# A change to a kernel

A Trainium2 kernel in raw Bass. Each change is traced through the code before it is run; then its result is given, and at the end why.

## The inputs

From the reference program:

~~~python
kernel_name = 'mk_prb_d2_jaxref_r8_a19ec6'
~~~

The reference program's inputs, by name, type and shape:

~~~text
L0_attn_qz: float32 [8, 512, 128]
L0_attn_ternary_factor_u: float32 [1024, 128]
L0_attn_ternary_factor_v: float32 [1024, 128]
L0_ffn_Wr: float32 [8, 128]
L0_ffn_Wqkv: float32 [8, 128, 384]
L0_ffn_Wo: float32 [8, 128, 128]
L1_attn_Wq: float32 [128, 64]
L1_attn_Wk: float32 [128, 64]
L1_attn_Wv: float32 [128, 64]
L1_attn_Wo: float32 [64, 128]
L1_attn_UL0: float32 [4, 4]
L1_attn_UL1: float32 [8, 8]
L1_attn_UL2: float32 [16, 8]
L1_attn_UL3: float32 [32, 8]
L1_attn_VR0: float32 [4, 4]
L1_attn_VR1: float32 [8, 8]
L1_attn_VR2: float32 [16, 8]
L1_attn_VR3: float32 [32, 8]
L1_attn_UR0: float32 [4, 4]
L1_attn_UR1: float32 [8, 8]
L1_attn_UR2: float32 [16, 8]
L1_attn_UR3: float32 [32, 8]
L1_attn_VL0: float32 [4, 4]
L1_attn_VL1: float32 [8, 8]
L1_attn_VL2: float32 [16, 8]
L1_attn_VL3: float32 [32, 8]
L1_ffn_w_gate: int32 [384, 128]
L1_ffn_w_up: int32 [384, 128]
L1_ffn_w_down: int32 [128, 384]
~~~

## The kernel

This version passes the check below. Parts that the changes do not touch are left out, as marked.

~~~python
from contextlib import ExitStack
import concourse.bass as bass
import numpy as np
from concourse import mybir
F32 = mybir.dt.float32
F32R = mybir.dt.float32r
I32 = mybir.dt.int32
ALU = mybir.AluOpType
ACT = mybir.ActivationFunctionType
AX = mybir.AxisListType
P = 128
B, T, D = 8, 512, 128
TB = T // P
EPS = 1e-5
C, R = 16, 64
PAIRS = C // 2
FACTOR_SCALE = 0.03125
E, KSEL = 8, 64
NROT = 64
EW = 3 * P + 2 * NROT + P
MASKED = -3.0e38
NPICK = 2 + 2 * E
DH, LEAF = 64, 4
LEVELS = [(4, 4, 8), (8, 8, 4), (16, 8, 2), (32, 8, 1)]
NF = 7
ROUNDS = 6
HIDDEN = 384
HC = HIDDEN // P
W_SCALE = 1.0 / 127.0
UNITS = 2 * TB
F_BANKS = 3
TH_SLOTS = 4
L1_STEPS = [("norm", 0), ("k", 0), ("q", 0), ("v", 0)]
for _f in range(NF):
    L1_STEPS += [("B", _f), ("A", _f), ("C", _f)] + ([("D", _f)] if _f >= 2 else [])
for _h in range(HC):
    L1_STEPS += [("gate", _h), ("up", _h)]
L1_STEPS += [("den", 0), ("down", 0)]
NL = len(L1_STEPS)
STEP_AT = {s: n for n, s in enumerate(L1_STEPS)}
BY_ACT = ("norm", "v", "B")
N_ACT = sum(kind in BY_ACT for kind, _ in L1_STEPS)
N_DVE = NL - N_ACT
def emptied_before(step):
    own = step[0] in BY_ACT
    return sum((kind in BY_ACT) == own for kind, _ in L1_STEPS[:STEP_AT[step] + 1])
L1_STATS_SLOT, L1_ROWS_SLOT = 2, 4
L1_SLOTS = [6, 8, 10, 13] + [n for n in range(15, 8 * 8) if n % 8 not in (3, 4)]
def round_of(kind, f):
    if f < 2:
        return 0, f
    return f - 1, 0 if kind == "C" else 1
def prep_index(g, k):
    return k - 1 if isinstance(g, int) and g < 0 else g * 5 + 3 + k
def build(nc, io):
    ctx = ExitStack()
    with ctx:
        def sb(name, shape, dt=F32):
            return ctx.enter_context(nc.sbuf_tensor(name, shape, dt))
        def sem(name):
            return ctx.enter_context(nc.semaphore(name))
        bank = [ctx.enter_context(nc.psum_tensor(f"bank{n}", [P, 512], F32)) for n in range(8)]
        f_bank = bank[0:F_BANKS]
        o_bank = bank[3:5]
        prep_bank, l1_bank, y_bank = bank[5], bank[6], bank[7]
        last_banks = [l1_bank] + bank[0:6]
        x_all = sb("x_all", [P, B, TB, D])
        xn1T = sb("xn1T", [P, B + 1, T])
        ident = sb("ident", [P, P])
        ones = sb("ones", [P, 512])
        uT_w, vT_w = sb("uT_w", [P, C * R]), sb("vT_w", [P, C * R])
        u_w, v_w = sb("u_w", [P, PAIRS, D]), sb("v_w", [P, PAIRS, D])
        kk_w, qq_w, vv_w = sb("kk_w", [P, P]), sb("qq_w", [P, P]), sb("vv_w", [P, P])
        wo2 = sb("wo2", [P, D])
        top_w, bot_w = sb("top_w", [P, ROUNDS, DH]), sb("bot_w", [P, ROUNDS, DH])
        zsel = sb("zsel", [P, 1])
        wg, wu = sb("wg", [P, HIDDEN]), sb("wu", [P, HIDDEN])
        wd = sb("wd", [P, HC, D])
        NA, NB_, ND = NF * P, NF * P, (NF - 2) * P
        e_str = sb("e_str", [P, NA + NB_ + ND], F32R)
        e_swp = sb("e_swp", [P, NA + NB_ + ND], F32R)
        E_AT = {"A": 0, "B": NA, "C": NA, "D": NA + NB_ - 2 * P}
        u_stk, v_stk, v_swp = (sb(n, [P, 2, 2, T], F32R) for n in ("u_stk", "v_stk", "v_swp"))
# ... lines 84 to 92 left out
        sums = sb("sums", [P, 2, 2])
        small = sb("small", [P, 8])
        def view(a, shape):
            if len(shape) == 2:
                return a.rearrange("p (a b) -> p a b", a=shape[0])
            if len(shape) == 3:
                return a.rearrange("p (a b c) -> p a b c", a=shape[0], b=shape[1])
            return a
        ARENA, UPPER = 15712, 5644
        arena = sb("arena", [P, ARENA])
        early = ExitStack()
        upper = early.enter_context(nc.sbuf_tensor("upper", [P, UPPER], F32))
        at, at_upper = [0], [0]
        def take(*shape):
            n = int(np.prod(shape))
            at[0] += n
            assert at[0] <= ARENA, at[0]
            return view(arena[:, at[0] - n:at[0]], shape)
        def take_upper(*shape):
            n = int(np.prod(shape))
            at_upper[0] += n
            assert at_upper[0] <= UPPER, at_upper[0]
            return view(upper[:, at_upper[0] - n:at_upper[0]], shape)
# ... lines 116 to 120 left out
        iota1 = take(KSEL)
        tokens = take(T)
        picks = take(B, (E // 2) * NPICK)
        iv_s = take(2, 2, E // 2)
        token_at = take(TB)
        causal = take(P)
        we, wo_e = take(2, EW - P), take(2, P)
        xg_s = take_upper(T)
        t2q, t2k = take_upper(T), take_upper(T)
        qf, kf = take_upper(T), take_upper(T)
        v_s, s1, ptT, avT = (take_upper(TB, P) for _ in range(4))
        y_s = take_upper(2, TB, P)
        nmax, rsum, rinv = take_upper(TB), take_upper(TB), take_upper(TB)
        at_upper[0] = 0
        wr_w = take_upper(E)
        lg = take_upper(T)
        xn_g = take_upper(2, TB, D)
        stats1 = take_upper(B, TB, 6)
        table = take_upper(TB, P)
        at[0] = E * B * KSEL
# ... lines 141 to 150 left out
        e_raw = take(NA + NB_ + ND)
        wi = take(3 * HIDDEN).bitcast(I32)
        at[0] = 0
        u_raw, v_raw = take(T), take(T)
        u_tok, v_tok = take(2, TB, P), take(2, TB, P)
        th = take(TH_SLOTS, T)
        o_s = [take(2, T), take(2, T)]
        xn2T, kmin, kexp, kf32, bs, bs6, ab, pre = (take(T) for _ in range(8))
        y_sb, gated = kmin, ab
        pc = [take(2, T), take(2, T)]
        tg = take(T)
        hid = take(HC, T)
        early.close()
        uv_hl = [sb(n, [P, 2, C * R], F32R) for n in ("u_hl", "v_hl")]
        gu_hl = [sb(n, [P, 2, HIDDEN], F32R) for n in ("gate_hl", "up_hl")]
        xn1_hl, xn2_hl = sel_r[:, 0:2], sel_r[:, 2:4]
        s_stage, s_const, s_x = sem("stage_loaded"), sem("consts_loaded"), [sem("x_half0_loaded"), sem("x_half1_loaded")]
        s_hi, s_parts = sem("weights_high"), sem("weight_parts_ready")
        s_x1, s_x2 = sem("xn1_parts_ready"), sem("xn2_parts_ready")
        s_prep_w, s_ones, s_powc = sem("weights_split"), sem("ones_set"), sem("powc_set")
# ... lines 171 to 180 left out
        s_qk_hi, s_xgs = sem("qk_passed_rows"), sem("picked_copied")
        s_selw, s_scat, s_ffn = (sem(n) for n in ("selT_ready", "scattered", "ffn_added"))
        s_chain = sem("dve_chain")
        s_prep_full, s_prep_free = sem("prep_bank_full"), sem("prep_bank_free")
        s_us, s_vs_rdy = sem("u_stack_ready"), sem("v_stack_ready")
        s_f, s_th, s_out, s_oe = sem("scores_full"), sem("tanh_done"), sem("unit_done"), sem("o_evacuated")
        s_lf, s_la, s_ld = sem("l1_bank_full"), sem("l1_emptied_by_act"), sem("l1_emptied_by_dve")
        def wait_emptied(engine, step, L):
            if step[0] in BY_ACT:
                engine.wait_ge(s_la, L * N_ACT + emptied_before(step))
            else:
                engine.wait_ge(s_ld, L * N_DVE + emptied_before(step))
        s_stats2, s_rstd2, s_xn2 = sem("l1_stats"), sem("l1_rstd"), sem("l1_xn")
        s_min, s_exp, s_stk, s_tanh = sem("l1_min"), sem("l1_exp"), sem("l1_stack"), sem("l1_tanh")
        s_y, s_ysb, s_yo, s_yfree = sem("l1_y"), sem("l1_y_copied"), sem("l1_y_out"), sem("l1_y_bank_free")
        s_st = sem("stored")
        consts = [(ident, io["ident"]), (uT_w, io["uT"]), (vT_w, io["vT"]),
                  (u_w, io["u"].rearrange("(j p) d -> p j d", p=P)), (v_w, io["v"].rearrange("(j p) d -> p j d", p=P)),
                  (kk_w, io["wk2"]), (qq_w, io["wq2"]), (vv_w, io["wv2"]), (wo2, io["wo2"]),
                  (top_w, io["top"]), (bot_w, io["bot"]), (zsel, io["zsel"])]
        phase_consts = [(wr_w, io["wrT"]), (table, io["table"].rearrange("(k p) c -> p k c", p=P)),
                        (causal, io["causal"]), (iota1, io["iota1"]),
                        (tokens, io["tokens"]), (token_at, io["token_at"])]
        wi_v = wi.rearrange("p (a b) -> p a b", a=3)
        def pairs(fori, body, tail=0):
# ... lines 206 to 208 left out
            for n in range(B - tail, B):
                body(n, n % 2)
        def lagged(fori, first, second):
            def both(n, par):
                first(n + 1, 1 - par)
                second(n, par)
            first(0, 0)
            for n in range(2):
                both(n, n)
            fori(1, B // 2 - 1, lambda m: [both(m * 2 + par, par) for par in range(2)])
            both(B - 2, 0)
            second(B - 1, 1)
        def fori_of(engine):
            def fori(lo, hi, body):
                with engine.Fori(lo, hi) as m:
                    body(m)
            return fori
        def later(n):
            return not (isinstance(n, int) and n < 2)
        def after_first(n):
            return not (isinstance(n, int) and n < 1)
        block = ctx.enter_context(nc.Block())
        @block.sync
        def _(sp):
# ... lines 233 to 243 left out
            def load_qkv(n, par):
                sp.wait_ge(s_vd, n + 1)
                sp.dma_start(we[:, par], io["we"][n + 2, :, 0:EW - P]).then_inc(s_we[par], 16)
            def load_wo(n, par):
                sp.wait_ge(s_yd, n + 1)
                sp.dma_start(wo_e[:, par], io["we"][n + 2, :, EW - P:EW]).then_inc(s_wo[par], 16)
            sp.wait_ge(s_prep_w, 1)
            def move_rows(n, ep, par):
                sp.wait_ge(s_ys, n + 1)
                for half in range(2):
                    sp.dma_start(y_all[64 * par:64 * par + 64].rearrange("p (q r) e d -> p q r e d", r=2)[:, :, half, ep, :],
                                 y_s[64 * half:64 * half + 64, par]).then_inc(s_ymv[par], 16)
# ... lines 256 to 268 left out
            with sp.Fori(0, B) as n:
                sp.wait_ge(s_ld, n * N_DVE + N_DVE)
                sp.dma_start(io["out"][n].rearrange("(k p) d -> p k d", p=P), x_all[:, n]).then_inc(s_st, 16)
            sp.wait_ge(s_st, 16 * B)
        @block.gpsimd
        def _(pool):
            pool.memset(powc[:], -0.5).then_inc(s_powc, 1)
            pool.memset(ones[:], 1.0).then_inc(s_ones, 1)
            pool.memset(xn1T[:, B, :], 0.0).then_inc(s_ones, 1)
            pool.dma_start(e_raw[:, 0:NA + NB_ + ND], io["e"]).then_inc(s_stage, 16)
            pool.dma_start(wi_v[:], io["wi"]).then_inc(s_stage, 16)
            pool.wait_ge(s_powc, 1)
            for h in range(2):
                half = slice(h * B // 2, (h + 1) * B // 2)
                pool.wait_ge(s_stats, h + 1)
                pool.tensor_tensor(rstd1[:, half], ve1[:, half], powc[:].unsqueeze(2).broadcast_to([P, B // 2, TB]), ALU.pow)\
                    .then_inc(s_rstd, 1)
            pool.wait_ge(s_stage, 32)
            pool.tensor_copy(e_str[:], e_raw[:]).then_inc(s_hi, 1)
            pool.wait_ge(s_hi, 1)
            pool.tensor_scalar(wg[:], wi_v[:, 0], W_SCALE, None, ALU.mult)
            pool.tensor_scalar(wu[:], wi_v[:, 1], W_SCALE, None, ALU.mult)
            pool.tensor_scalar(wd[:], wi_v[:, 2].rearrange("p (h d) -> p h d", h=HC), W_SCALE, None, ALU.mult).then_inc(s_hi, 1)
            pool.wait_ge(s_hi, 2)
            pool.tensor_copy(e_swp[64:128, :], e_raw[64:128, :]).then_inc(s_hi, 1)
            pool.wait_ge(s_hi, 3)
            pool.tensor_tensor(e_swp[0:64, :], e_raw[0:64, :], e_str[0:64, :], ALU.subtract).then_inc(s_hi, 1)
            pool.wait_ge(s_hi, 4)
            for lo, n in ((2 * P, NA), (NA + 2 * P, NA + NB_), (NA + NB_, NA + NB_ + ND)):
                ins = pool.tensor_tensor(e_str[64:128, lo:n], e_raw[64:128, lo:n], e_str[64:128, lo:n], ALU.subtract)
            ins.then_inc(s_prep_w, 1)
            pool.wait_ge(s_ymv[0], 16 * E)
            pool.wait_ge(s_ymv[1], 16 * E)
            whole = [(uT_w, uv_hl[0]), (vT_w, uv_hl[1]), (wg, gu_hl[0]), (wu, gu_hl[1])]
            for w, parts in whole:
                pool.tensor_copy(parts[:, 0], w[:]).then_inc(s_hi, 1)
            pool.wait_ge(s_hi, 4 + len(whole))
            for w, parts in whole:
                pool.tensor_tensor(parts[:, 1], w[:], parts[:, 0], ALU.subtract).then_inc(s_parts, 1)
            with pool.Fori(0, B) as n:
                pool.wait_ge(s_stats2, n + 1)
                pool.tensor_tensor(rstd_s[:], ve[:], powc[:].broadcast_to([P, TB]), ALU.pow).then_inc(s_rstd2, 1)
        @block.vector
        def _(dve):
            chain = [0, 0]
            def link(ins):
                ins.then_inc(s_chain, 1)
                chain[1] += 1
                dve.wait_ge(s_chain, chain[0] + chain[1])
            def carry():
                nc.vector.memset(idle[:], 0.0)
# ... lines 320 to 326 left out
            def variances(n, mv):
                carry()
                for k in range(TB):
                    ins = nc.vector.bn_stats(stats[:, k], x_all[:, n, k])
                link(ins)
                carry()
                for k in range(TB):
                    ins = nc.vector.bn_aggr(mv[:, k], stats[:, k])
                return ins
            def normalised(dst, n, mean, inv):
                for k in range(TB):
                    ins = nc.vector.tensor_scalar(dst[:, k], x_all[:, n, k], mean[:, k], inv[:, k],
                                                  ALU.subtract, ALU.mult)
                return ins
            def first_norm(n, par):
                nc.vector.tensor_copy(mr_s[:, par, 0], mv1[:, n, :, 0])
                link(nc.vector.tensor_copy(mr_s[:, par, 1], rstd1[:, n]))
                return normalised(xn_g[:, par], n, mr_s[:, par, 0].unsqueeze(2), mr_s[:, par, 1].unsqueeze(2))
# ... lines 345 to 356 left out
            def dve_fori(links):
                return lambda lo, hi, body: loop(lo, hi, links, body)
            dve.wait_ge(s_rstd, 2)
            def ln1(n, par):
                if later(n):
                    dve.wait_ge(s_xT, n - 1)
                first_norm(n, par).then_inc(s_xn, 1)
# ... lines 364 to 404 left out
            def expert(n, par, m):
# ... lines 406 to 425 left out
                link(nc.vector.tensor_reduce(nmax[:], s1[:], AX.X, ALU.max))
                nc.vector.tensor_scalar(nmax[:], nmax[:], -1.0, None, ALU.mult).then_inc(s_sm, 1)
                if after_first(n):
                    expert_rows(n - 1, 1 - par, m if par else m - 1)
# ... lines 430 to 436 left out
            def split(raw, stk, par):
                nc.vector.tensor_copy(stk[0:64, par, 0], raw[0:64])
                link(nc.vector.tensor_copy(stk[64:128, par, 1], raw[64:128]))
                nc.vector.tensor_tensor(stk[64:128, par, 0], raw[0:64], stk[0:64, par, 0], ALU.subtract)
                return nc.vector.tensor_tensor(stk[0:64, par, 1], raw[64:128], stk[64:128, par, 1], ALU.subtract)
            def prep_u(g, q, par):
                dve.wait_ge(s_prep_free, prep_index(g, 1) + 1)
                if q is not None:
                    dve.wait_ge(s_f, (q - 1) * 16)
                split(u_raw, u_stk, par).then_inc(s_us, 1)
            def prep_v(g, par):
                dve.wait_ge(s_prep_free, prep_index(g, 2) + 1)
                link(split(v_raw, v_stk, par))
                nc.vector.tensor_copy(v_swp[0:64, par], v_stk[64:128, par])
                nc.vector.tensor_copy(v_swp[64:128, par], v_stk[0:64, par]).then_inc(s_vs_rdy, 1)
            def add_g(i, j):
                g = i * 8 + j
                dve.wait_ge(s_prep_full, prep_index(g, 0) + 1)
                nb = i if j else i - 1
                nc.vector.scalar_tensor_tensor(x_all[:, nb], prep_bank[:].rearrange("p (k d) -> p k d", k=TB),
                                               0.5 * FACTOR_SCALE ** 2, x_all[:, nb], ALU.mult, ALU.add).then_inc(s_prep_free, 1)
            def evac_o(g, j, o, k):
                dve.wait_ge(s_out, g * 8 + 4 * (o + 1))
                if k is not None:
                    dve.wait_ge(s_prep_full, k)
                nc.vector.tensor_scalar(o_s[j % 2][:, o], o_bank[o][:], sums[:, o, j % 2:j % 2 + 1], None, ALU.add)\
                  .then_inc(s_oe, 1)
            def split2(src, stk):
                link(nc.vector.tensor_copy(stk[:], src[:]))
                nc.vector.tensor_tensor(stk[64:128], src[64:128], stk[64:128], ALU.subtract).then_inc(s_stk, 1)
            def l1_statistics(L):
                link(variances(L, mv_s))
                nc.vector.tensor_scalar(ve[:], mv_s[:, :, 1], EPS, None, ALU.add).then_inc(s_stats2, 1)
            def l1_rows(L):
                dve.wait_ge(s_rstd2, L + 1)
                normalised(xn_s, L, mv_s[:, :, 0:1], rstd_s[:].unsqueeze(2)).then_inc(s_xn2, 1)
            def l1(step, L, banks):
                kind, f = step
                s, bk = L * NL + STEP_AT[step], banks[STEP_AT[step] % len(banks)]
                if kind == "norm":
                    pass
                elif kind in ("k", "q"):
                    nth = L * 2 + (1 if kind == "k" else 2)
                    if kind == "k":
                        wait_emptied(dve, ("norm", 0), L)
                        nc.vector.tensor_tensor(xn2_hl[:, 1], xn2T[:], xn2_hl[:, 0], ALU.subtract).then_inc(s_x2, 1)
                    dve.wait_ge(s_lf, s + 1)
                    nc.vector.tensor_scalar(kmin[:], bk[:], 0.0, None, ALU.min).then_inc(s_min, 1)
                    dve.wait_ge(s_exp, nth)
                    nc.vector.scalar_tensor_tensor(kf32[:], bk[:], 0.0, kexp[:], ALU.max, ALU.add).then_inc(s_ld, 1)
                    wait_emptied(dve, step, L)
                    split2(kf32, k_stk if kind == "k" else q_stk)
                elif kind == "v":
                    wait_emptied(dve, step, L)
                    split2(kf32, vl_stk)
                elif kind == "A":
                    dve.wait_ge(s_lf, s + 1)
                    wait_emptied(dve, ("B", f), L)
                    nc.vector.tensor_tensor(ab[:], bk[:], (bs6 if f == NF - 1 else bs)[:], ALU.mult).then_inc(s_ld, 1)
                    wait_emptied(dve, step, L)
                    link(nc.vector.tensor_tensor_scan(pre[:], ones[:], ab[:], 0.0, ALU.mult, ALU.add))
                elif kind in "CD":
                    r, half = round_of(kind, f)
                    dve.wait_ge(s_lf, s + 1)
                    if kind == "C" and f != 1:
                        dve.wait_ge(s_y, L * ROUNDS + max(r - 1, 0))
                    nc.vector.tensor_tensor(pc[half][:, r % 2], bk[:], pre[:], ALU.mult).then_inc(s_ld, 1)
                elif kind == "den":
                    dve.wait_ge(s_lf, s + 1)
                    nc.vector.tensor_scalar(small[:, 0:TB], bk[:, 0:TB], 1e-6, None, ALU.max).then_inc(s_ld, 1)
                    wait_emptied(dve, step, L)
                    link(nc.vector.reciprocal(small[:, TB:2 * TB], small[:, 0:TB]))
                    dve.wait_ge(s_yo, L + 1)
                    for k in range(TB):
                        ins = nc.vector.scalar_tensor_tensor(x_all[:, L, k], y_bank[:, k * P:(k + 1) * P], small[:, TB + k:TB + k + 1],
                                                             x_all[:, L, k], ALU.mult, ALU.add)
                    ins.then_inc(s_yfree, 1)
                elif kind == "gate":
                    if f:
                        wait_emptied(dve, ("up", f - 1), L)
                    dve.wait_ge(s_tanh, L * HC + f + 1)
                    nc.vector.scalar_tensor_tensor(gated[:], tg[:], 1.0, bk[:], ALU.add, ALU.mult).then_inc(s_ld, 1)
                elif kind == "up":
                    dve.wait_ge(s_lf, s + 1)
                    wait_emptied(dve, ("gate", f), L)
                    nc.vector.scalar_tensor_tensor(hid[:, f], gated[:], 0.5, bk[:], ALU.mult, ALU.mult).then_inc(s_ld, 1)
                elif kind == "down":
                    dve.wait_ge(s_lf, s + 1)
                    dve.wait_ge(s_yfree, L + 1)
                    nc.vector.tensor_tensor(x_all[:, L], bk[:].rearrange("p (k d) -> p k d", k=TB), x_all[:, L],
                                            ALU.add).then_inc(s_ld, 1)
            def split_rows(batch):
                link(nc.vector.tensor_copy(xn1_hl[:, 0], xn1T[:, batch]))
                nc.vector.tensor_tensor(xn1_hl[:, 1], xn1T[:, batch], xn1_hl[:, 0], ALU.subtract).then_inc(s_x1, 1)
            prep_u(-1, None, 0)
            prep_v(-1, 0)
# ... lines 533 to 549 left out
            def add_experts(n, par):
                dve.wait_ge(s_scat, n + 1)
                nc.vector.tensor_tensor(x_all[:, n], bank[par][:].rearrange("p (k d) -> p k d", k=TB), x_all[:, n],
                                        ALU.add).then_inc(s_ffn, 1)
            lagged(dve_fori(2), weights_back, add_experts)
            dve.wait_ge(s_ffn, B)
            nc.vector.memset(bs6[64:128], 1.0)
            def iteration(i, attn, second):
                steps = iter(L1_STEPS if second else [])
                if not attn:
                    add_g(i, 0)
                    dve.wait_ge(s_prep_free, prep_index(i * 8, 0) + 1)
                    l1_statistics(i - 1)
                    l1_rows(i - 1)
                    for st in steps:
                        l1(st, i - 1, last_banks)
                    return
                for j in range(PAIRS):
                    g = i * 8 + j
                    for u in range(UNITS):
                        if u == 1 and (second or j):
                            add_g(i, j)
                        if second and j * UNITS + u == L1_STATS_SLOT:
                            dve.wait_ge(s_prep_free, prep_index(g, 0) + 1)
                            l1_statistics(i - 1)
                        if second and j * UNITS + u == L1_ROWS_SLOT:
                            l1_rows(i - 1)
                        if second and j * UNITS + u in L1_SLOTS[:NL]:
                            l1(next(steps), i - 1, [l1_bank])
                        if u == 2:
                            prep_u(g, g + 1 if second or j else None, (j + 1) % 2)
                        if u == 3:
                            prep_v(g, (j + 1) % 2)
                        if u % TB == TB - 1:
                            evac_o(g, j, u // TB, prep_index(g - 1, 0) + 1 if second or j >= 2 else None)
                        if j == PAIRS - 1 and u == 0:
                            dve.wait_ge(s_prep_full, prep_index(g - 1, 2) + 1)
                            split_rows(i + 1)
            iteration(0, True, False)
            links = [0]
            def body(i):
                iteration(i, True, True)
# ... lines 592 to 594 left out
        def _(act):
            def copy(dst, src):
                return nc.scalar.activation(dst, src, ACT.Copy)
            def transposed(n, par):
                act.wait_ge(s_xT, n + 1)
                copy(xn1T[:, n], bank[par][:]).then_inc(s_xnT, 1)
            def logits(n, par):
                act.wait_ge(s_lg, n + 1)
                copy(lg8[0:E, n], bank[2 + par][0:E]).then_inc(s_lgc, 1)
# ... lines 604 to 614 left out
            def picked_rows(n):
                copy(xg_s[:], xgT[:, n].rearrange("p b q -> p (b q)")).then_inc(s_xgs, 1)
# ... lines 617 to 646 left out
            def prep_raw(g, k, raw, total, par, q):
                act.wait_ge(s_prep_full, prep_index(g, k) + 1)
                if not (isinstance(g, int) and g < 0):
                    act.wait_ge(s_us if k == 1 else s_vs_rdy, g + 1)
                    act.wait_ge(s_prep_full, 4 if isinstance(g, int) and g == 0 else prep_index(g, 0))
                if q is not None:
                    act.wait_ge(s_oe, (q - 1) * 2)
                nc.scalar.activation(raw[:], prep_bank[:], ACT.Copy, accum_out=total[:, par:par + 1]).then_inc(s_prep_free, 1)
            def prep_tok(g, k, tok, par, q):
                act.wait_ge(s_prep_full, prep_index(g, k) + 1)
                if q is not None:
                    act.wait_ge(s_out, (q - 1) * 8)
                copy(tok[:, par].rearrange("p k c -> p (k c)"), prep_bank[:]).then_inc(s_prep_free, 1)
            def tanh_unit(i, n0):
                for n in (n0, n0 + 1):
                    act.wait_ge(s_f, i * 128 + n + 1)
                    if n0 >= 4:
                        act.wait_ge(s_out, i * 64 + n0 // 2 - 1)
                    elif not isinstance(i, int):
                        act.wait_ge(s_out, i * 64 + n0 // 2 - 1)
                    nc.scalar.activation(th[:, n % TH_SLOTS], f_bank[n % F_BANKS][:], ACT.Tanh,
                                         scale=0.5 * FACTOR_SCALE ** 2).then_inc(s_th, 1)
            def l1(step, L, banks):
                kind, f = step
                s, bk = L * NL + STEP_AT[step], banks[STEP_AT[step] % len(banks)]
                if kind == "norm":
                    act.wait_ge(s_lf, s + 1)
                    copy(xn2_hl[:, 0], bk[:])
                    copy(xn2T[:], bk[:]).then_inc(s_la, 1)
                elif kind in ("k", "q"):
                    nth = L * 2 + (1 if kind == "k" else 2)
                    act.wait_ge(s_min, nth)
                    nc.scalar.activation(kexp[:], kmin[:], ACT.Exp).then_inc(s_exp, 1)
                elif kind == "v":
                    act.wait_ge(s_lf, s + 1)
                    act.wait_ge(s_stk, L * 3 + 2)
                    copy(kf32[:], bk[:]).then_inc(s_la, 1)
                elif kind == "B":
                    act.wait_ge(s_lf, s + 1)
                    if f:
                        wait_emptied(act, ("A", f - 1), L)
                    if f == NF - 1:
                        copy(bs6[0:64], bk[0:64]).then_inc(s_la, 1)
                    else:
                        copy(bs[:], bk[:]).then_inc(s_la, 1)
                elif kind == "up" and f == 0:
                    act.wait_ge(s_y, L * ROUNDS + ROUNDS)
                    copy(y_sb[:], y_bank[:]).then_inc(s_ysb, 1)
                elif kind == "gate":
                    act.wait_ge(s_lf, s + 1)
                    if f:
                        wait_emptied(act, ("gate", f - 1), L)
                    nc.scalar.activation(tg[:], bk[:], ACT.Tanh, scale=0.5).then_inc(s_tanh, 1)
            prep_raw(-1, 1, u_raw, sums[:, 1], 0, None)
            prep_raw(-1, 2, v_raw, sums[:, 0], 0, None)
            prep_tok(-1, 3, u_tok, 0, None)
            prep_tok(-1, 4, v_tok, 0, None)
            act.wait_ge(s_ffn, B)
            def iteration(i, attn, second):
                steps = iter(L1_STEPS if second else [])
                if attn:
                    tanh_unit(i, 0)
                    for j in range(PAIRS):
                        g = i * 8 + j
                        q = g + 1
                        for u in range(UNITS):
                            if j * UNITS + u < PAIRS * UNITS - 1:
                                tanh_unit(i, 2 * (j * UNITS + u + 1))
                            q1 = q if second or j else None
                            if u == 2:
                                prep_raw(g, 1, u_raw, sums[:, 1], (j + 1) % 2, q1)
                            if u == 3:
                                prep_raw(g, 2, v_raw, sums[:, 0], (j + 1) % 2, q1)
                            if u == 5:
                                prep_tok(g, 3, u_tok, (j + 1) % 2, q1)
                            if u == 6:
                                prep_tok(g, 4, v_tok, (j + 1) % 2, q1)
                            if second and j * UNITS + u in L1_SLOTS[:NL]:
                                l1(next(steps), i - 1, [l1_bank])
                else:
                    for st in steps:
                        l1(st, i - 1, last_banks)
# ... lines 729 to 733 left out
        def _(pe):
            def mm(out, lhsT, rhs, start=True, stop=True):
                return nc.tensor.matmul(out, lhsT, rhs, start=start, stop=stop)
            pe.wait_ge(s_const, 16 * (len(consts) + len(phase_consts)))
            def transposes(n, par):
                pe.wait_ge(s_xn, n + 1)
# ... lines 740 to 829 left out
            expert_out(E - 1, 1, E // 2 - 1, False)
            def product(bk, w_hl, cols, x_hl):
                mm(bk[:], w_hl[:, 0, cols], x_hl[:, 0], True, False)
                mm(bk[:], w_hl[:, 0, cols], x_hl[:, 1], False, False)
                return mm(bk[:], w_hl[:, 1, cols], x_hl[:, 0], False, True)
            def prep(g, k, j, batch):
                n = prep_index(g, k)
                pe.wait_ge(s_prep_free, n)
                pair = slice(j * P, (j + 1) * P)
                if k in (1, 2) and isinstance(g, int) and g < 0:
                    ins = mm(prep_bank[:], (uT_w if k == 1 else vT_w)[:, pair], xn1T[:, 0])
                elif k in (1, 2):
                    if j == 0 and k == 1:
                        pe.wait_ge(s_x1, batch + 1)
                    ins = product(prep_bank, uv_hl[k - 1], pair, xn1_hl)
                else:
                    if k == 3:
                        pe.wait_ge(s_prep_free, prep_index(g, 2) + 1)
                    for t in range(TB):
                        ins = nc.tensor.transpose(prep_bank[:, t * P:(t + 1) * P], (u_raw if k == 3 else v_raw)[:, t * P:(t + 1) * P],
                                                  ident[:])
                ins.then_inc(s_prep_full, 1)
            def project(g, j):
                pe.wait_ge(s_prep_free, prep_index(g, 0))
                pe.wait_ge(s_oe, g * 2)
                was = (j - 1) % PAIRS
                for t in range(TB):
                    for o, w in enumerate((u_w, v_w)):
                        ins = mm(prep_bank[:, t * P:(t + 1) * P], o_s[was % 2][:, o, t * P:(t + 1) * P], w[:, was], o == 0, o == 1)
                ins.then_inc(s_prep_full, 1)
            def scores(i, un):
                j, u = un // UNITS, un % UNITS
                par, o, blk = j % 2, u // TB, u % TB
                if u == 0:
                    pe.wait_ge(s_us, i * PAIRS + j + 1)
                    pe.wait_ge(s_vs_rdy, i * PAIRS + j + 1)
                for h in range(2):
                    n = 2 * un + h
                    if n >= F_BANKS:
                        pe.wait_ge(s_th, i * 128 + n - F_BANKS + 1)
                    elif not isinstance(i, int):
                        pe.wait_ge(s_th, i * 128 - (1, 0, 2)[n])
                    bk = f_bank[n % F_BANKS]
                    cols = slice(blk * P, (blk + 1) * P)
                    if o == 0:
                        mm(bk[:], v_stk[:, par, h, cols], u_stk[:, par, h], True, False)
                        ins = mm(bk[:], v_swp[:, par, h, cols], u_stk[:, par, h], False, True)
                    else:
                        mm(bk[:], u_stk[:, par, h, cols], v_stk[:, par, h], True, False)
                        ins = mm(bk[:], u_stk[:, par, h, cols], v_swp[:, par, h], False, True)
                    ins.then_inc(s_f, 1)
            def weighted(i, un, first_batch):
                j, u = un // UNITS, un % UNITS
                par, o, blk = j % 2, u // TB, u % TB
                g = i * PAIRS + j
                if u == 0:
                    pe.wait_ge(s_prep_free, 4 if first_batch and j == 0 else prep_index(g - 1, 4) + 1)
                if blk == 0 and not (first_batch and j == 0):
                    pe.wait_ge(s_oe, g * 2 - 1 + o)
                pe.wait_ge(s_th, i * 128 + 2 * un + 2)
                tok = (v_tok, u_tok)[o]
                for h in range(2):
                    rows = slice(64 * h, 64 * h + 64)
                    ins = mm(o_bank[o][rows], tok[:, par, blk, rows], th[:, (2 * un + h) % TH_SLOTS], blk == 0, blk == TB - 1)
                ins.then_inc(s_out, 1)
            def spread(bk, step, f):
                at0 = E_AT[step] + f * P
# ... lines 897 to 901 left out
            def y_round(r, L):
                wait_emptied(pe, ("C", 1) if r == 0 else ("D", r + 1), L)
                if r == 0:
                    pe.wait_ge(s_yfree, L)
                mm(y_bank[0:64], top_w[:, r], pc[0][:, r % 2], r == 0, r == ROUNDS - 1)
                mm(y_bank[64:128], bot_w[:, r], pc[1][:, r % 2], r == 0, r == ROUNDS - 1).then_inc(s_y, 1)
            def l1(step, L, banks):
                kind, f = step
                at, bk = STEP_AT[step], banks[STEP_AT[step] % len(banks)]
                if kind == "C" and f >= 2:
                    y_round(f - 2, L)
                if kind == "gate" and f == 0:
                    y_round(ROUNDS - 1, L)
                if kind == "norm":
                    pe.wait_ge(s_xn2, L + 1)
                if kind == "B" and f == 0:
                    pe.wait_ge(s_stk, L * 3 + 3)
                if kind == "k":
                    wait_emptied(pe, ("norm", 0), L)
                if kind == "down":
                    wait_emptied(pe, ("up", HC - 1), L)
                if at >= len(banks):
                    wait_emptied(pe, L1_STEPS[at - len(banks)], L)
                elif at == 0:
                    pe.wait_ge(s_ld, L * N_DVE)
                if kind == "norm":
                    for t in range(TB):
                        ins = nc.tensor.transpose(bk[:, t * P:(t + 1) * P], xn_s[:, t], ident[:])
                elif kind in ("k", "q", "v"):
                    ins = mm(bk[:], {"k": kk_w, "q": qq_w, "v": vv_w}[kind][:], xn2T[:])
                elif kind in ("A", "B", "C", "D"):
                    ins = spread(bk, kind, f)
                elif kind == "den":
                    for t in range(TB):
                        ins = mm(bk[:, t:t + 1], pc[0][:, (ROUNDS - 1) % 2, t * P:(t + 1) * P], zsel[:])
                elif kind in ("gate", "up"):
                    if kind == "gate" and f == 0:
                        pe.wait_ge(s_x2, L + 1)
                    ins = product(bk, gu_hl[kind == "up"], slice(f * P, (f + 1) * P), xn2_hl)
                elif kind == "down":
                    for t in range(TB):
                        for h in range(HC):
                            ins = mm(bk[:, t * P:(t + 1) * P], hid[:, h, t * P:(t + 1) * P], wd[:, h], h == 0, h == HC - 1)
                ins.then_inc(s_lf, 1)
                if kind == "den":
                    pe.wait_ge(s_ysb, L + 1)
                    for t in range(TB):
                        ins = mm(y_bank[:, t * P:(t + 1) * P], y_sb[:, t * P:(t + 1) * P], wo2[:])
                    ins.then_inc(s_yo, 1)
# ... lines 951 to 966 left out
            pe.wait_ge(s_ones, 2)
            def iteration(i, attn, second):
                steps = iter(L1_STEPS if second else [])
                if not attn:
                    project(i * PAIRS, 0)
                    pe.wait_ge(s_prep_free, prep_index(i * PAIRS, 0) + 1)
                    for st in steps:
                        l1(st, i - 1, last_banks)
                    return
                scores(i, 0)
                for j in range(PAIRS):
                    g = i * PAIRS + j
                    for u in range(UNITS):
                        un = j * UNITS + u
                        if un < PAIRS * UNITS - 1:
                            scores(i, un + 1)
                        weighted(i, un, not second)
                        if u == 1 and (second or j):
                            project(g, j)
                        if u in (2, 3, 5, 6):
                            prep(g, {2: 1, 3: 2, 5: 3, 6: 4}[u], (j + 1) % PAIRS, i if j < PAIRS - 1 else i + 1)
                        if second and un in L1_SLOTS[:NL]:
                            l1(next(steps), i - 1, [l1_bank])
            pe.wait_ge(s_parts, 4)
            pe.wait_ge(s_x1, 1)
            iteration(0, True, False)
            with pe.Fori(1, B) as i:
                iteration(i, True, True)
            iteration(B, False, True)
def tables():
# ... lines 997 to 1003 left out
    return {
# ... lines 1005 to 1007 left out
        "tokens": np.tile(np.arange(T, dtype=np.float32), (P, 1)),
        "token_at": (np.arange(TB)[None, :] * P + at[:, None]).astype(np.float32),
        "iota1": np.tile(np.arange(1, KSEL + 1, dtype=np.float32), (P, 1)),
        "zsel": (at >= 64).astype(np.float32)[:, None],
    }
def laid_out(x):
# ... lines 1014 to 1017 left out
    we = np.concatenate([wq, wk, wq[:, :, turned], wk[:, :, turned], wv, wo], axis=2)
# ... lines 1019 to 1028 left out
    for lv, (bs, r, nodes) in enumerate(LEVELS):
        UL, VR, UR, VL = (x[f"L1_attn_{w}{lv}"] for w in ("UL", "VR", "UR", "VL"))
# ... lines 1031 to 1056 left out
def kernel(**inputs):
# ... lines 1058 to 1060 left out
    arrays, io = {}, {}
    for name, a in {**laid_out({k: np.asarray(v) for k, v in inputs.items()}), **tables()}.items():
        a = np.ascontiguousarray(a)
        arrays[f"in_{name}"] = a
        io[name] = nc.dram_tensor(f"in_{name}", a.shape, mybir.dt.from_np(a.dtype), kind="ExternalInput").ap()
    io["out"] = nc.dram_tensor("out_0", (B, T, D), F32, kind="ExternalOutput").ap()
# ... lines 1067 to 1069 left out
~~~

## The check

Each version is built for the chip and then run in the instruction-level simulator with its race detector on. The run must end, and the outputs must be finite and agree with the reference within bounds. A version can fail by a data race, a semaphore race, a deadlock, NaN or inf, wrong values, a read of memory that it has not written, or a refusal by the build. The simulator fills memory that was never written with NaN and refuses most reads of bytes that still belong to an earlier tile.

## Change 1, to the kernel above

~~~diff
--- before.py
+++ after.py
@@ -30,7 +30,7 @@
 UNITS = 2 * TB
 F_BANKS = 3
 TH_SLOTS = 4
-L1_STEPS = [("norm", 0), ("k", 0), ("q", 0), ("v", 0)]
+L1_STEPS = [("back", 0), ("norm", 0), ("k", 0), ("q", 0), ("v", 0)]
 for _f in range(NF):
     L1_STEPS += [("B", _f), ("A", _f), ("C", _f)] + ([("D", _f)] if _f >= 2 else [])
 for _h in range(HC):
@@ -44,8 +44,8 @@
 def emptied_before(step):
     own = step[0] in BY_ACT
     return sum((kind in BY_ACT) == own for kind, _ in L1_STEPS[:STEP_AT[step] + 1])
-L1_STATS_SLOT, L1_ROWS_SLOT = 2, 4
-L1_SLOTS = [6, 8, 10, 13] + [n for n in range(15, 8 * 8) if n % 8 not in (3, 4)]
+L1_STATS_SLOT, L1_ROWS_SLOT = 3, 5
+L1_SLOTS = [2, 6, 8, 10, 13] + [n for n in range(15, 8 * 8) if n % 8 not in (3, 4)]
 def round_of(kind, f):
     if f < 2:
         return 0, f
@@ -68,13 +68,10 @@
         xn1T = sb("xn1T", [P, B + 1, T])
         ident = sb("ident", [P, P])
         ones = sb("ones", [P, 512])
-        uT_w, vT_w = sb("uT_w", [P, C * R]), sb("vT_w", [P, C * R])
-        u_w, v_w = sb("u_w", [P, PAIRS, D]), sb("v_w", [P, PAIRS, D])
         kk_w, qq_w, vv_w = sb("kk_w", [P, P]), sb("qq_w", [P, P]), sb("vv_w", [P, P])
         wo2 = sb("wo2", [P, D])
         top_w, bot_w = sb("top_w", [P, ROUNDS, DH]), sb("bot_w", [P, ROUNDS, DH])
         zsel = sb("zsel", [P, 1])
-        wg, wu = sb("wg", [P, HIDDEN]), sb("wu", [P, HIDDEN])
         wd = sb("wd", [P, HC, D])
         NA, NB_, ND = NF * P, NF * P, (NF - 2) * P
         e_str = sb("e_str", [P, NA + NB_ + ND], F32R)
@@ -98,10 +95,15 @@
             if len(shape) == 3:
                 return a.rearrange("p (a b c) -> p a b c", a=shape[0], b=shape[1])
             return a
-        ARENA, UPPER = 15712, 5644
+        ARENA, UPPER = 14848, 6924
         arena = sb("arena", [P, ARENA])
         early = ExitStack()
-        upper = early.enter_context(nc.sbuf_tensor("upper", [P, UPPER], F32))
+        def sb_early(name, shape):
+            return early.enter_context(nc.sbuf_tensor(name, shape, F32))
+        u_w, v_w = sb_early("u_w", [P, PAIRS * D]), sb_early("v_w", [P, PAIRS * D])
+        uT_w, vT_w = sb_early("uT_w", [P, C * R]), sb_early("vT_w", [P, C * R])
+        wg, wu = sb_early("wg", [P, HIDDEN]), sb_early("wu", [P, HIDDEN])
+        upper = sb_early("upper", [P, UPPER])
         at, at_upper = [0], [0]
         def take(*shape):
             n = int(np.prod(shape))
@@ -124,14 +126,15 @@
         iv_s = take(2, 2, E // 2)
         token_at = take(TB)
         causal = take(P)
-        we, wo_e = take(2, EW - P), take(2, P)
+        we, wo_e = take_upper(2, EW - P), take(2, P)
+        mark = at_upper[0]
         xg_s = take_upper(T)
         t2q, t2k = take_upper(T), take_upper(T)
         qf, kf = take_upper(T), take_upper(T)
         v_s, s1, ptT, avT = (take_upper(TB, P) for _ in range(4))
         y_s = take_upper(2, TB, P)
         nmax, rsum, rinv = take_upper(TB), take_upper(TB), take_upper(TB)
-        at_upper[0] = 0
+        at_upper[0] = mark
         wr_w = take_upper(E)
         lg = take_upper(T)
         xn_g = take_upper(2, TB, D)
@@ -154,13 +157,16 @@
         u_raw, v_raw = take(T), take(T)
         u_tok, v_tok = take(2, TB, P), take(2, TB, P)
         th = take(TH_SLOTS, T)
-        o_s = [take(2, T), take(2, T)]
+        o_s = take(2, T)
+        gT = take(T)
         xn2T, kmin, kexp, kf32, bs, bs6, ab, pre = (take(T) for _ in range(8))
         y_sb, gated = kmin, ab
         pc = [take(2, T), take(2, T)]
         tg = take(T)
         hid = take(HC, T)
         early.close()
+        o_hl = sb("o_hl", [P, 2, 2, T], F32R)
+        w_hl = [sb(n, [P, 2, PAIRS * D], F32R) for n in ("u_w_hl", "v_w_hl")]
         uv_hl = [sb(n, [P, 2, C * R], F32R) for n in ("u_hl", "v_hl")]
         gu_hl = [sb(n, [P, 2, HIDDEN], F32R) for n in ("gate_hl", "up_hl")]
         xn1_hl, xn2_hl = sel_r[:, 0:2], sel_r[:, 2:4]
@@ -184,6 +190,7 @@
         s_prep_full, s_prep_free = sem("prep_bank_full"), sem("prep_bank_free")
         s_us, s_vs_rdy = sem("u_stack_ready"), sem("v_stack_ready")
         s_f, s_th, s_out, s_oe = sem("scores_full"), sem("tanh_done"), sem("unit_done"), sem("o_evacuated")
+        s_oh, s_ol = sem("o_high_ready"), sem("o_low_ready")
         s_lf, s_la, s_ld = sem("l1_bank_full"), sem("l1_emptied_by_act"), sem("l1_emptied_by_dve")
         def wait_emptied(engine, step, L):
             if step[0] in BY_ACT:
@@ -195,7 +202,8 @@
         s_y, s_ysb, s_yo, s_yfree = sem("l1_y"), sem("l1_y_copied"), sem("l1_y_out"), sem("l1_y_bank_free")
         s_st = sem("stored")
         consts = [(ident, io["ident"]), (uT_w, io["uT"]), (vT_w, io["vT"]),
-                  (u_w, io["u"].rearrange("(j p) d -> p j d", p=P)), (v_w, io["v"].rearrange("(j p) d -> p j d", p=P)),
+                  (u_w[:].rearrange("p (j d) -> p j d", j=PAIRS), io["u"].rearrange("(j p) d -> p j d", p=P)),
+                  (v_w[:].rearrange("p (j d) -> p j d", j=PAIRS), io["v"].rearrange("(j p) d -> p j d", p=P)),
                   (kk_w, io["wk2"]), (qq_w, io["wq2"]), (vv_w, io["wv2"]), (wo2, io["wo2"]),
                   (top_w, io["top"]), (bot_w, io["bot"]), (zsel, io["zsel"])]
         phase_consts = [(wr_w, io["wrT"]), (table, io["table"].rearrange("(k p) c -> p k c", p=P)),
@@ -299,12 +307,17 @@
             ins.then_inc(s_prep_w, 1)
             pool.wait_ge(s_ymv[0], 16 * E)
             pool.wait_ge(s_ymv[1], 16 * E)
-            whole = [(uT_w, uv_hl[0]), (vT_w, uv_hl[1]), (wg, gu_hl[0]), (wu, gu_hl[1])]
-            for w, parts in whole:
-                pool.tensor_copy(parts[:, 0], w[:]).then_inc(s_hi, 1)
-            pool.wait_ge(s_hi, 4 + len(whole))
-            for w, parts in whole:
-                pool.tensor_tensor(parts[:, 1], w[:], parts[:, 0], ALU.subtract).then_inc(s_parts, 1)
+            done = 4
+            for whole in ([(uT_w, uv_hl[0]), (vT_w, uv_hl[1]), (wg, gu_hl[0]), (wu, gu_hl[1])], [(u_w, w_hl[0]), (v_w, w_hl[1])]):
+                if whole[0][0] is u_w:
+                    pool.wait_ge(s_prep_full, 2)
+                for w, parts in whole:
+                    pool.tensor_copy(parts[:, 0], w[:]).then_inc(s_hi, 1)
+                done += len(whole)
+                pool.wait_ge(s_hi, done)
+                for w, parts in whole:
+                    pool.tensor_tensor(parts[:, 1], w[:], parts[:, 0], ALU.subtract).then_inc(s_parts, 1)
+                pool.wait_ge(s_parts, 4)
             with pool.Fori(0, B) as n:
                 pool.wait_ge(s_stats2, n + 1)
                 pool.tensor_tensor(rstd_s[:], ve[:], powc[:].broadcast_to([P, TB]), ALU.pow).then_inc(s_rstd2, 1)
@@ -450,21 +463,27 @@
                 nc.vector.tensor_copy(v_swp[0:64, par], v_stk[64:128, par])
                 nc.vector.tensor_copy(v_swp[64:128, par], v_stk[0:64, par]).then_inc(s_vs_rdy, 1)
             def add_g(i, j):
-                g = i * 8 + j
-                dve.wait_ge(s_prep_full, prep_index(g, 0) + 1)
-                nb = i if j else i - 1
-                nc.vector.scalar_tensor_tensor(x_all[:, nb], prep_bank[:].rearrange("p (k d) -> p k d", k=TB),
-                                               0.5 * FACTOR_SCALE ** 2, x_all[:, nb], ALU.mult, ALU.add).then_inc(s_prep_free, 1)
-            def evac_o(g, j, o, k):
+                dve.wait_ge(s_prep_full, prep_index(i * PAIRS + j, 0) + 1)
+                if j == 1:
+                    ins = nc.vector.tensor_scalar(gT[:], prep_bank[:], 0.5 * FACTOR_SCALE ** 2, None, ALU.mult)
+                else:
+                    ins = nc.vector.scalar_tensor_tensor(gT[:], prep_bank[:], 0.5 * FACTOR_SCALE ** 2, gT[:], ALU.mult, ALU.add)
+                ins.then_inc(s_prep_free, 1)
+            def evac_o(g, j, o, some_before):
                 dve.wait_ge(s_out, g * 8 + 4 * (o + 1))
-                if k is not None:
-                    dve.wait_ge(s_prep_full, k)
-                nc.vector.tensor_scalar(o_s[j % 2][:, o], o_bank[o][:], sums[:, o, j % 2:j % 2 + 1], None, ALU.add)\
+                if some_before:
+                    dve.wait_ge(s_ol, g * 2 - 1 + o)
+                nc.vector.tensor_scalar(o_s[:, o], o_bank[o][:], sums[:, o, j % 2:j % 2 + 1], None, ALU.add)\
                   .then_inc(s_oe, 1)
+            def low_o(g, o):
+                dve.wait_ge(s_oe, g * 2 + o + 1)
+                dve.wait_ge(s_oh, g * 2 + o + 1)
+                nc.vector.tensor_tensor(o_hl[:, o, 1], o_s[:, o], o_hl[:, o, 0], ALU.subtract).then_inc(s_ol, 1)
             def split2(src, stk):
                 link(nc.vector.tensor_copy(stk[:], src[:]))
                 nc.vector.tensor_tensor(stk[64:128], src[64:128], stk[64:128], ALU.subtract).then_inc(s_stk, 1)
             def l1_statistics(L):
+                wait_emptied(dve, ("back", 0), L)
                 link(variances(L, mv_s))
                 nc.vector.tensor_scalar(ve[:], mv_s[:, :, 1], EPS, None, ALU.add).then_inc(s_stats2, 1)
             def l1_rows(L):
@@ -473,8 +492,10 @@
             def l1(step, L, banks):
                 kind, f = step
                 s, bk = L * NL + STEP_AT[step], banks[STEP_AT[step] % len(banks)]
-                if kind == "norm":
-                    pass
+                if kind == "back":
+                    dve.wait_ge(s_lf, s + 1)
+                    nc.vector.tensor_tensor(x_all[:, L], bk[:].rearrange("p (k d) -> p k d", k=TB), x_all[:, L],
+                                            ALU.add).then_inc(s_ld, 1)
                 elif kind in ("k", "q"):
                     nth = L * 2 + (1 if kind == "k" else 2)
                     if kind == "k":
@@ -558,7 +579,7 @@
                 steps = iter(L1_STEPS if second else [])
                 if not attn:
                     add_g(i, 0)
-                    dve.wait_ge(s_prep_free, prep_index(i * 8, 0) + 1)
+                    l1(next(steps), i - 1, last_banks)
                     l1_statistics(i - 1)
                     l1_rows(i - 1)
                     for st in steps:
@@ -567,10 +588,11 @@
                 for j in range(PAIRS):
                     g = i * 8 + j
                     for u in range(UNITS):
+                        if u == TB:
+                            low_o(g, 0)
                         if u == 1 and (second or j):
                             add_g(i, j)
                         if second and j * UNITS + u == L1_STATS_SLOT:
-                            dve.wait_ge(s_prep_free, prep_index(g, 0) + 1)
                             l1_statistics(i - 1)
                         if second and j * UNITS + u == L1_ROWS_SLOT:
                             l1_rows(i - 1)
@@ -581,7 +603,9 @@
                         if u == 3:
                             prep_v(g, (j + 1) % 2)
                         if u % TB == TB - 1:
-                            evac_o(g, j, u // TB, prep_index(g - 1, 0) + 1 if second or j >= 2 else None)
+                            evac_o(g, j, u // TB, second or j)
+                            if u == UNITS - 1:
+                                low_o(g, 1)
                         if j == PAIRS - 1 and u == 0:
                             dve.wait_ge(s_prep_full, prep_index(g - 1, 2) + 1)
                             split_rows(i + 1)
@@ -657,6 +681,11 @@
                 if q is not None:
                     act.wait_ge(s_out, (q - 1) * 8)
                 copy(tok[:, par].rearrange("p k c -> p (k c)"), prep_bank[:]).then_inc(s_prep_free, 1)
+            def high_o(g, j, o, some_before):
+                act.wait_ge(s_out, g * 8 + 4 * (o + 1))
+                if some_before:
+                    act.wait_ge(s_prep_full, prep_index(g, 0) + 1)
+                nc.scalar.activation(o_hl[:, o, 0], o_bank[o][:], ACT.Identity, bias=sums[:, o, j % 2:j % 2 + 1]).then_inc(s_oh, 1)
             def tanh_unit(i, n0):
                 for n in (n0, n0 + 1):
                     act.wait_ge(s_f, i * 128 + n + 1)
@@ -702,6 +731,7 @@
             prep_tok(-1, 3, u_tok, 0, None)
             prep_tok(-1, 4, v_tok, 0, None)
             act.wait_ge(s_ffn, B)
+            act.wait_ge(s_parts, 6)
             def iteration(i, attn, second):
                 steps = iter(L1_STEPS if second else [])
                 if attn:
@@ -712,6 +742,8 @@
                         for u in range(UNITS):
                             if j * UNITS + u < PAIRS * UNITS - 1:
                                 tanh_unit(i, 2 * (j * UNITS + u + 1))
+                            if u % TB == TB - 1:
+                                high_o(g, j, u // TB, second or j)
                             q1 = q if second or j else None
                             if u == 2:
                                 prep_raw(g, 1, u_raw, sums[:, 1], (j + 1) % 2, q1)
@@ -851,11 +883,11 @@
                 ins.then_inc(s_prep_full, 1)
             def project(g, j):
                 pe.wait_ge(s_prep_free, prep_index(g, 0))
-                pe.wait_ge(s_oe, g * 2)
+                pe.wait_ge(s_ol, g * 2)
                 was = (j - 1) % PAIRS
-                for t in range(TB):
-                    for o, w in enumerate((u_w, v_w)):
-                        ins = mm(prep_bank[:, t * P:(t + 1) * P], o_s[was % 2][:, o, t * P:(t + 1) * P], w[:, was], o == 0, o == 1)
+                passes = [(o, a, b) for o in range(2) for a, b in ((0, 0), (0, 1), (1, 0))]
+                for n, (o, a, b) in enumerate(passes):
+                    ins = mm(prep_bank[:], w_hl[o][:, a, was * D:(was + 1) * D], o_hl[:, o, b], n == 0, n == len(passes) - 1)
                 ins.then_inc(s_prep_full, 1)
             def scores(i, un):
                 j, u = un // UNITS, un % UNITS
@@ -886,6 +918,7 @@
                     pe.wait_ge(s_prep_free, 4 if first_batch and j == 0 else prep_index(g - 1, 4) + 1)
                 if blk == 0 and not (first_batch and j == 0):
                     pe.wait_ge(s_oe, g * 2 - 1 + o)
+                    pe.wait_ge(s_oh, g * 2 - 1 + o)
                 pe.wait_ge(s_th, i * 128 + 2 * un + 2)
                 tok = (v_tok, u_tok)[o]
                 for h in range(2):
@@ -924,7 +957,11 @@
                     wait_emptied(pe, L1_STEPS[at - len(banks)], L)
                 elif at == 0:
                     pe.wait_ge(s_ld, L * N_DVE)
-                if kind == "norm":
+                if kind == "back":
+                    pe.wait_ge(s_prep_free, prep_index((L + 1) * PAIRS, 0) + 1)
+                    for t in range(TB):
+                        ins = nc.tensor.transpose(bk[:, t * P:(t + 1) * P], gT[:, t * P:(t + 1) * P], ident[:])
+                elif kind == "norm":
                     for t in range(TB):
                         ins = nc.tensor.transpose(bk[:, t * P:(t + 1) * P], xn_s[:, t], ident[:])
                 elif kind in ("k", "q", "v"):
@@ -987,7 +1024,7 @@
                             prep(g, {2: 1, 3: 2, 5: 3, 6: 4}[u], (j + 1) % PAIRS, i if j < PAIRS - 1 else i + 1)
                         if second and un in L1_SLOTS[:NL]:
                             l1(next(steps), i - 1, [l1_bank])
-            pe.wait_ge(s_parts, 4)
+            pe.wait_ge(s_parts, 6)
             pe.wait_ge(s_x1, 1)
             iteration(0, True, False)
             with pe.Fori(1, B) as i:
~~~

### Trace

1. Hunks in order.
- A step `("back", 0)` heads `L1_STEPS`, slot 2 is added, and the statistics and rows slots become 3 and 5.
- `uT_w`, `vT_w`, `u_w`, `v_w`, `wg`, `wu` move into the early region. ARENA becomes 14848 and UPPER 6924.
- `we` moves to upper, with `mark`.
- `o_s` is single, and `gT`, `o_hl`, `w_hl` are new. `s_oh` and `s_ol` are new.
- The `u_w`/`v_w` load views change, and the pool splits two more weights.
- `add_g` accumulates into `gT`. `evac_o`, `low_o`, `high_o` and `project` are new or reworked.
- PE and DVE gain "back", and PE and ACT wait for `s_parts` 6.

2. Step counts. NL = 5 + 26 + 6 + 2 = 39. BY_ACT gives 1+1+7 = 9, so N_DVE = 30. The DVE increments are back 1, k/q 2, A 7, C 7, D 5, den 1, gate 3, up 3, down 1 = 30. Slots: 5 + 37 = 42, at least 39. ACT has no branch for "back" and only consumes the step. The counts agree.

3. Seven-bank rotation in the last iteration. Every step and its bank shift by one, and a step at index 8 or later waits on the same predecessor as before. C0 (index 7) now waits for back. Norm lands on bank 0, v on bank 3, B0 on bank 4, A0 on bank 5. Are old readers gone? PE `project(64,0)` waits `s_ol` 128, and each low waits on `s_oe` and `s_oh`. `weighted` has waited for all tanhs, and `s_prep_free` is waited before the steps. Nothing is left on those banks.

4. Batch bookkeeping of `gT`. For i=0: j=1 writes pair 0, j=2..7 add pairs 1..6, and i=1, j=0 adds pair 7. Then back adds to `x_all[:, 0]`. The middle trip i=4 and last i=8 (`add_g(8,0)`) do the same. PE's back waits `prep_index((L+1)*PAIRS, 0)+1`; for L=0 that is 44, which is `add_g(1,0)`'s own increment. Can `add_g(1,1)` overwrite `gT` during the transposes? DVE's back has waited `s_lf` s+1 at slot 2, long before slot 9. DVE's own read of `gT` after writing it: `prep_u` waits `prep_index(g,1)+1`, a count that includes the earlier `add_g`.

5. Shapes. `mm(prep_bank, w_hl[o][:, a, was*D:...], o_hl[:, o, b])` is [128,128]ᵀ × [128,512] = [D, T], one bank. The passes are high·high, high·low, low·high per o, started once and stopped once. Four fp32 transposes give token on partition and d in columns, which is `x_all[:, L]`'s layout. The 0.5·FACTOR_SCALE² factor is kept. The algebra is unchanged.

6. Removed wait: statistics waited on `s_prep_free`. Now `wait_emptied(dve, ("back",0), L)` waits `s_ld` ≥ 30L+1, the increment of the new writer of `x_all`. Back sits in slot 2, statistics in 3, rows in 5, norm in 6. That covers the read.

7. `o_s` reuse. `evac_o(g,o)` waits `s_ol` ≥ 2g−1+o, exactly `low_o(g-1,o)`. For g=1, o=0 that is 1; for g=63, o=1 it is 126. `o_hl` high: ACT waits `s_prep_full` ≥ prep_index(g,0)+1, so `project(g)` has read g−1. `o_hl` low: DVE waited for the same count in `add_g` at u=1, before u=4. For g=0 nothing precedes. Each reuse has its wait.

8. `o_bank` reuse by PE. At u=0 it waits both `s_oe` and `s_oh` ≥ 2g−1; at u=4 ≥ 2g. Both readers of g−1 are covered.

9. `sums` as ACT's bias after ACT's own `accum_out`: does anything order the two? `weighted` at u=0 waits `s_prep_free` ≥ prep_index(g-1,4)+1, which includes the raw copies, then raises `s_out`, which `high_o` waits on. For overwriting, `prep_raw` waits `s_oe` ≥ 2g for DVE; ACT's own earlier bias read belongs to g−1, and PE's `s_ol` wait in `project`, followed by newer `s_prep_full` values, follows it. The order holds.

10. Two readers of one bank. `evac_o` (DVE) and `high_o` (ACT) both wait the same `s_out` value and nothing orders one against the other. The PSUM page of the Trainium skill says a ScalarE read with a VectorE read of one bank and quadrant raises a collision on silicon. Elsewhere the kernel orders such pairs, for instance gate through `s_tanh`. Whether the check's detector counts two reads is not shown by any line. No bytes are changed by either, so simulated values cannot differ. This stays open as a risk.

11. Deadlock at u=3/4 and u=7. DVE's `low_o(g,0)` needs ACT's `high_o` at u=3, which needs `weighted` u=3 and `project(g)` of u=1. Project needs `low_o(g-1,1)`, earlier on DVE. At u=7 ACT reaches `high_o`, which waits only on PE, before its step of that slot, so DVE's u=7 wait for a tanh is met. Slot 2: PE issues prep k=1 and then back; of this trip's work both need only `add_g` from slot 1, and back's `s_ld` wait counts steps of earlier trips. No cycle appears.

12. Early region in words: `u_w` 0–1024, `v_w` –2048, `uT_w` –3072, `vT_w` –4096, `wg` –4480, `wu` –4864, upper –11788. After the close: `o_hl` 0–2048, `w_hl` 2048–6144, `uv_hl` –10240, `gu_hl` –11776. It fits. The first pool group reads 2048–4864 and writes from 6144 up. `w_hl` then overwrites `uT_w`, `vT_w`, `wg`, `wu`, and the pool has waited `s_parts` 4 and `s_prep_full` 2 (the two matmuls on `uT_w`, `vT_w`). `o_hl` covers `u_w`, `v_w`; ACT waits `s_parts` 6 first and DVE waits `s_oh`. `we`, `y_s` and `nmax` are under later buffers, but `s_ymv` on both parities follows the last expert's chain.

13. Upper sum: 1024+512+1024+1024+2048+1024+12 = 6668, within 6924. The second layout starts at `mark`, so it spares `we`. Late arena: 3072+2048+1024+512+4096+2048+512+1536 = 14848, exactly ARENA. The early arena takes lie partly in unseen lines; the first layout loses 1024 against ARENA's 864, and the `e_raw` layout cannot be added up.

14. Total space grows by −4864−864+6144 = 416 words (1664 B). The full total includes unseen tensors and cannot be formed.

15. Operands: Identity with a [P,1] bias from PSUM to SBUF is legal on ScalarE. The pool touches only SBUF. `w_hl` and `o_hl` are F32R written by engines, as the existing split tensors are. The flattened `u_w` matches `parts[:, 0]` at 1024 columns.

16. Weighing. Waits, counts, layout and algebra all close. The riskiest new access is `o_hl` over `u_w`/`v_w`, closed by `act.wait_ge(s_parts, 6)`. The remaining doubts are the unordered ACT and DVE reads of `o_bank`, then unseen space. The forecast is a pass, with the bank conflict as the leading alternative.

Verdict before the run: it passes the check (chance of passing: 72 in 100).

### Result

The version failed with a data race.

~~~text
PsumBankConflict: PSUM bank conflict (core 0): Activation READ(bank4) and the earlier DVE READ(bank4) both use PSUM bank 4, partitions 0-31, and nothing orders them: the earlier instruction is DVE instruction #438 and engine Activation is only synchronized with DVE instructions through #435.
Prior Instruction I-1086 : DVE TensorScalarPtr wait:S[unit_done]>=8 out=[dt.float32@arena_set+5632:[[14848, 128], [1, 512]]] in=[dt.float32@bank4_set:[[512, 128], [1, 512]], dt.float32@sums_set+2:[[4, 128], [1, 1]]] op0=AluOpType.add reverse0=False op1=AluOpType.bypass reverse1=False apply_transpose=False is_tensor_scalar_addr=False is_scalar_tensor_tensor=False is_tensor_tensor_scan=False negate_second_output=False  update:S[o_evacuated]++1
Current Instruction I-2667 : ACT Activation wait:S[unit_done]>=8 out=[dt.float32r@o_hl_set+1024:[[2048, 128], [1, 512]]] in=[dt.float32@bank4_set:[[512, 128], [1, 512]], dt.float32@sums_set+2:[[4, 128], [1, 1]], 1, 0] func=ActivationFunctionType.Identity  update:S[o_high_ready]++1
~~~

## Trying a fix

Step 10 found it: ACT I-2667 (`high_o`) and DVE I-1086 (`evac_o`) read bank4 after the same `unit_done` >= 8, while ACT is synchronized with DVE only through #435, not #438. `evac_o` must wait for `s_oh`, which `low_o` already needs, avoiding a new cross-engine dependency.

~~~diff
--- before.py
+++ after.py
@@ -474,4 +474,5 @@
                 if some_before:
                     dve.wait_ge(s_ol, g * 2 - 1 + o)
+                dve.wait_ge(s_oh, g * 2 + o + 1)
                 nc.vector.tensor_scalar(o_s[:, o], o_bank[o][:], sums[:, o, j % 2:j % 2 + 1], None, ALU.add)\
                   .then_inc(s_oe, 1)
~~~

The count `g * 2 + o + 1` is the increment of `high_o(g, o)`, so DVE reads either `o_bank` only after ACT. `high_o` does not wait for `evac_o` of the same unit, and DVE's slot-7 step precedes the evacuation as before, so no cycle appears. PE still waits for both readers. No space is added. The remaining risk is a later fault hidden by this early stop, such as one in the middle loop or last iteration. Chance of passing: 82 in 100.

The patched version passed the check.

The pass confirms the cause and the forecast that no cycle appears; the patched version was not run on a chip. This cures the fault and gives up only the chance for `evac_o` to read before `high_o`. The forecast's "slot-7 step" has to be read as the step at `u == 7`: `L1_SLOTS` holds no 7, and its first slot with `u == 7` is 15. For `o == 0`, `prep_v` already forced this order, so waiting only for `o == 1` would also do.

## Why change 1 failed

Two engines must not read one PSUM bank and quadrant at the same time, as the message and the Trainium skill's PSUM page both have it. Before the change DVE alone read the sums that `weighted` leaves in `o_bank`. A chip would likely be harmed too: one count releases both reads, and that page measured error 1004 and mostly wrong data for overlapping ScalarE and VectorE reads. This kernel on a chip: not run.

The trace in hindsight. Step 10 reached the pair and then let it go: "Whether the check's detector counts two reads is not shown by any line." The skill's rule that it cited was reason enough to treat an unordered pair as a fault. The argument that "simulated values cannot differ" answers a different question, since the detector judges order and not values. Step 16 then ranked the unordered pair below a pass.

Step 10 is also too broad in saying that nothing orders the reads. For `o == 0`, ACT issues `high_o` before `prep_raw(g, 2, ...)`, and `prep_v` waits for that copy before `evac_o`. At `u == 7` of the first batch nothing similar stands between the reads. Tracing `u == 3` and `u == 7` separately would have made the race at `o == 1` definite.

The counts in steps 2, 4, 7, 12, 13 and 14 hold on recount.

To carry over. When a change gives a PSUM bank a second reader on another engine in the same quadrant, look for a wait, or a chain of waits through other instructions, that orders the two reads against each other at each place where they occur; a shared wait on the matmul that filled the bank does not order them.
